# A change to a kernel

A Trainium2 kernel in raw Bass. Each change is traced through the code before it is run; then its result is given, and at the end why.

## The inputs

From the reference program:

~~~python
kernel_name = 'mk_perceiver_d1_seqx_r2_0635d6'
~~~

The reference program's inputs, by name, type and shape:

~~~text
x: float32 [32, 32, 1024]
ctx_512: float32 [32, 257, 256]
L0_xattn_Wq: float32 [1024, 1024]
L0_xattn_Wkv_expand: float32 [2048, 256]
L0_xattn_Wout: float32 [1024, 1024]
L0_attn_nu_log: float32 [128]
L0_attn_theta_log: float32 [128]
L0_attn_B_re: float32 [128, 1024]
L0_attn_B_im: float32 [128, 1024]
L0_attn_C_re: float32 [1024, 128]
L0_attn_C_im: float32 [1024, 128]
L0_attn_D: float32 [1024]
L0_ffn_in_gamma: float32 [1024]
L0_ffn_in_beta: float32 [1024]
L0_ffn_agg_w: float32 [1024, 1024]
L0_ffn_agg_b: float32 [1024]
L0_ffn_pn_gamma: float32 [1024]
L0_ffn_pn_beta: float32 [1024]
L0_ffn_d1_w: float32 [1024, 4096]
L0_ffn_d1_b: float32 [4096]
L0_ffn_d2_w: float32 [4096, 1024]
L0_ffn_d2_b: float32 [1024]
L0_ffn_bc_w: float32 [1024, 1024]
L0_ffn_bc_b: float32 [1024]
L0_ffn_gate_w: float32 [1024, 1024]
L0_ffn_gate_b: float32 [1024]
L0_ffn_out_gamma: float32 [1024]
L0_ffn_out_beta: float32 [1024]
~~~

## The kernel

This version passes the check below. Parts that the changes do not touch are left out, as marked.

~~~python
from contextlib import ExitStack
import concourse.bass as bass
from concourse import mybir
F32 = mybir.dt.float32
I32 = mybir.dt.int32
ALU = mybir.AluOpType
ACT = mybir.ActivationFunctionType
AX = mybir.AxisListType
P = 128
BANK = 512
TWO_PI = 6.283185307179586
MASKED = -1.0e38
LN_EPS = 1e-5
FFN_EPS = 1e-6
class Count:
    def __init__(self, sem):
        self.sem, self.n, self.term = sem, 0, 0
    def one(self, instruction, by=1):
        instruction.then_inc(self.sem, by)
        self.n += by
        return self.term + self.n
    def enter(self, turn, per_turn):
        self.start, self.per_turn, self.term = self.n, per_turn, turn * per_turn
    def leave(self, turns):
        assert self.n - self.start == self.per_turn, (self.n - self.start, self.per_turn)
        self.n, self.term = self.start + turns * self.per_turn, 0
def build(nc, x, xT, ctxT_d, wkT_d, wvT_d, wqT_d, woT_d, bT_d, cT_d, nu_log, theta_log, Dskip,
          in_gamma, in_beta, agg_w, agg_b, pn_gamma, pn_beta, d1_w, d1_b, d2_w, d2_b,
          bc_w, bc_b, gate_w, gate_b, out_gamma, out_beta, out):
    NB, SQ, D = x.shape
    L = 256
    HEADS = 16
    HD = D // HEADS
    KD, KL = D // P, L // P
    BT = P // SQ
    G = NB // BT
    TG = G // 2
    NST = nu_log.shape[0]
    HID = 4 * D
    NJ = 4
    W4 = D // NJ
    H4 = HID // NJ
    STEPS = 4
    assert SQ == 32 and P == NST and L == 2 * P and W4 == 256 and H4 == 2 * BANK and TG * P == BANK
    x_t = x.rearrange("b s d -> (b s) d").rearrange("(g p) d -> g p d", p=P)
    out_t = out.rearrange("b s d -> (b s) d").rearrange("(g p) d -> g p d", p=P)
    with ExitStack() as ctx:
        mem = ctx.enter_context(nc.sbuf_tensor("mem", [P, 53200], F32))
        ps = ctx.enter_context(nc.psum_tensor("ps", [P, 8 * BANK], F32))
        top = [0]
        def take(cols, at=None):
            lo = top[0] if at is None else at
            if at is None:
                top[0] += cols
            assert lo + cols <= 53200, lo + cols
            return mem[:, lo:lo + cols]
        def shaped(ap, **dims):
            return ap.rearrange("p (" + " ".join(dims) + ") -> p " + " ".join(dims), **dims)
        SLOT = 2 * D
        R_WQ = 0
        R_WKV = KD * D
        R_O = R_WKV + KL * 2 * D
        R_WO = R_O + G * D
        R_BC = R_WO + KD * D
        R_T = R_BC + 4 * D
# ... lines 66 to 78 left out
        R_U = R_T + 8 * D
# ... lines 80 to 83 left out
        QUAD, TOK = KD // 2, 2 * P
# ... lines 85 to 101 left out
        R_STATE = top[0]
        state = [shaped(take(2 * BT * 48), c=2, b=BT, t=48) for _ in range(2)]
        stmp = shaped(take(2 * P), c=2, b=BT, t=SQ)
        R_H = top[0]
        hT = shaped(take(2 * P), c=2, b=BT, t=SQ)
        R_SKIP = top[0]
# ... lines 108 to 140 left out
        ones = take(P)
        causal = take(SQ)
        group_mask = take(NJ)
        small = take(176)
        mvz = shaped(take(2 * G), g=G, c=2)
        zscale = take(G)
        zshift = take(G)
        mv8 = shaped(take(2 * G), g=G, c=2)
        veps8 = take(G)
        rs8 = take(G)
        power8 = take(G)
        tT = shaped(take(2 * P), c=2, m=P)
        ring = [take(SLOT, R_T + (1 + i) * SLOT) for i in range(3)]
        resident = [take(SLOT, R_WKV + i * SLOT) for i in range(2)] + [take(SLOT, R_O + i * SLOT) for i in range(4)] \
            + [take(SLOT, R_WO + i * SLOT) for i in range(4)] \
            + [take(SLOT, R_BC), take(SLOT, R_U + 6 * D), take(SLOT, R_BC + SLOT), take(SLOT, R_U + 2 * D)]
        bc_slot = resident[0:2] + resident[6:8]
        RING, RES = len(ring), len(resident)
        assert R_STATE + 2 * 2 * BT * 48 + 2 * P == R_U + 8 * D
        D1P = 2 * KD
        D2P = HID // P // 2
        PIECES = D1P + D2P
        assert (PIECES - RES) % RING == 0
        s6 = shaped(small[:, 0:12], a=2, c=6)
        mv = small[:, 12:14]
        veps = small[:, 14:15]
        rstd = small[:, 15:16]
        power = small[:, 16:17]
        mx = small[:, 17:33]
        rs = small[:, 33:49]
        ri = small[:, 49:65]
        ssm = small[:, 65:85]
        apow = shaped(small[:, 85:100], l=5, c=3)
        gam = small[:, 100:101]
        s6x = shaped(small[:, 160:172], a=2, c=6)
        mvx = small[:, 172:174]
        s6f = small[:, 101:107]
        s24 = shaped(small[:, 107:131], j=NJ, c=6)
        ssmk = small[:, 131:133]
        powers8 = small[:, 133:141]
        half = small[:, 141:142]
        scratch = small[:, 142:143]
        vz = small[:, 144:152]
        t_sum = [small[:, 152 + e:153 + e] for e in range(2)]
        t_nm = [small[:, 154 + e:155 + e] for e in range(2)]
        t_ssd = [small[:, 156 + e:157 + e] for e in range(2)]
        t_rs = [small[:, 158 + e:159 + e] for e in range(2)]
        x2_d = nc.dram_tensor("x2_spill", [G, P, D], F32, kind="Internal").ap()
        gate_d = nc.dram_tensor("gate_spill", [G, P, D], F32, kind="Internal").ap()
        def bank(i, cols=BANK):
            return ps[:, i * BANK:i * BANK + cols]
        TA, TB = bank(0), bank(1)
        def sem(name):
            return ctx.enter_context(nc.semaphore(name))
        const_ready = sem("const_ready")
        warm_ready = sem("warm_ready")
        ssm_in = sem("ssm_in")
        gam_ready = sem("gam_ready")
        ssm_pool = sem("ssm_pool")
        ssm_act = sem("ssm_act")
        ssm_arg = sem("ssm_arg")
        dve_chain = sem("dve_chain")
        pool_chain = sem("pool_chain")
        ctx_in = [sem(f"ctx_in{g}") for g in range(2)]
        wk_in = [sem(f"wk_in{h}") for h in range(4)]
        wv_in = sem("wv_in")
        xs_in = [sem(f"xs_in{g}") for g in range(2)]
        xT_in = [sem(f"xT_in{g}") for g in range(2)]
        wq_in = [sem(f"wq_in{q}") for q in range(4)]
        wo_in = sem("wo_in")
        b_in, c_in = sem("b_in"), sem("c_in")
        c_negated = sem("c_negated")
        state_zero = sem("state_zero")
        mean_diag, mean_full, xc_ready = sem("mean_diag"), sem("mean_full"), sem("xc_ready")
        v8_ready, rs_ready = sem("v8_ready"), sem("rs_ready")
        proj_full, proj_evac = sem("proj_full"), sem("proj_evac")
        wq_sums, x_sums = sem("wq_sums"), sem("x_sums")
        q_full, q_read = sem("q_full"), sem("q_read")
        first_copied = sem("first_copied")
        probs_zero = sem("probs_zero")
        x_loaded = sem("x_loaded")
        dskip_loaded = sem("dskip_loaded")
        a_full, a_free = sem("a_full"), sem("a_free")
        b_full, b_free = sem("b_full"), sem("b_free")
        var_ready = sem("var_ready")
        rstd_ready = sem("rstd_ready")
        o_full, o_evac = sem("o_full"), sem("o_evac")
        s_full, s_read = sem("s_full"), sem("s_read")
        shifted_ready = sem("shifted_ready")
        exp_ready = sem("exp_ready")
        pT_ready = sem("pT_ready")
        y_full, y_read = sem("y_full"), sem("y_read")
        x1n_ready = sem("x1n_ready")
        xd_ready = sem("xd_ready")
        bu_full, bu_evac = sem("bu_full"), sem("bu_evac")
        h_ready = sem("h_ready")
        c_full, c_read = sem("c_full"), sem("c_read")
        par_loaded = sem("par_loaded")
        gbias_loaded, dbias_loaded = sem("gbias_loaded"), sem("dbias_loaded")
        gw_loaded = sem("gw_loaded")
        slot_in = [sem(f"slot_in{i}") for i in range(RING)]
        slot_used = sem("slot_used")
        res_wkv, res_o, res_wo = sem("res_wkv"), sem("res_o"), sem("res_wo")
        res_one = {r: sem(f"res_one{r}") for r in range(9, RES)}
        zv_ready, zr_ready = sem("zv_ready"), sem("zr_ready")
        st_in, st_full = sem("st_in"), sem("st_full")
        tn_ready = sem("tn_ready")
        z_ready = sem("z_ready")
        hsum_ready, hid_ready = sem("hsum_ready"), sem("hid_ready")
        g_full, g_read = sem("g_full"), sem("g_read")
        tanh_ready = sem("tanh_ready")
        x2_stored = sem("x2_stored")
        agg_loaded, agg_full = sem("agg_loaded"), sem("agg_full")
        old_loaded, zx_loaded = sem("old_loaded"), sem("zx_loaded")
        pick_ready, hl_ready, cl_full = sem("pick_ready"), sem("hl_ready"), sem("cl_full")
        bc_in, bc_full = [sem(f"bc_in{i}") for i in range(4)], sem("bc_full")
        gate_stored = sem("gate_stored")
        gate_in, x2_in = ([sem(f"{name}{i}") for i in range(G)] for name in ("gate_in", "x2_in"))
        gamma_ready = sem("gamma_ready")
        bc_ready = sem("bc_ready")
        tail_in = sem("tail_in")
        bb_full, bb_read = sem("bb_full"), sem("bb_read")
        sum_ready, nm_ready, ssd_ready, rs_done, c_ready = (sem(n) for n in ("sum_ready", "nm_ready", "ssd_ready", "rs_done", "c_ready"))
        xb_full = sem("xb_full")
        fin_ready = sem("fin_ready")
        xd_half, bzero = sem("xd_half"), sem("bzero")
        zshift_ready = sem("zshift_ready")
        passed_dve, passed_pe = sem("passed_dve"), sem("passed_pe")
        out_done = sem("out_done")
        block = ctx.enter_context(nc.Block())
        K0, V0, K1, V1, PROJ = 0, KD, 2 * KD, 3 * KD, 4 * KD
        NP = KD // 2
        P1, P6, P7, P5, P2, P4, P3 = range(1, 8)
        U2, U3, C22, U4, C11, C21, C12 = range(1, 8)
        Q_END = 7 * 2 * NP
        def q_bank(p, product):
            return bank((1, 2, 3, 0)[(7 * p + product - P1) % 4], TOK)
        def score_bank(t, e):
            if t < TG:
                return bank(4 + 2 * (t // 2) + e)[:, t % 2 * TOK:(t % 2 + 1) * TOK]
            return bank((4 if t == TG + 1 else 6) + e, TOK)
        RESIDENT_Q = [2, 4, 5, 8, 9, 12, 14, 16, 18, 20, 22, 24, 27, 29]
        STREAMED_Q = [q for q in range(PIECES) if q not in RESIDENT_Q]
        AGG = KD // 2
        OLD = G - 2
        FIRST = [8, 42, 66, 96, 123]
        GAPS = [(2, 0, 1)] + [(2, 2, 1)] * (STEPS - 1)
        HID_A, HID_B = 11, 18
        def gates_after(step, q):
            first = FIRST[step] + sum(GAPS[step])
            return first + (q + 1) * (FIRST[step + 1] - first) // PIECES
        def half_done(step, q):
            u = gates_after(step, q)
            return divmod(u // KD - 1, 2) if u % KD == 0 and u != gates_after(step, q - 1) else None
        def used_to(step, q):
            assert q in STREAMED_Q
            return AGG - 1 + step * len(STREAMED_Q) + STREAMED_Q.index(q) + 1
        def piece_source(q):
            return d1_w[q] if q < D1P else d2_w[q - D1P]
        def as_piece(slot, q):
            return shaped(slot, j=NJ, n=BANK) if q < D1P else shaped(slot, j=2, n=D)
        @block.sync
        def _(sp):
            sp.dma_start(ctxT[0], ctxT_d[0]).then_inc(ctx_in[0], 16)
            sp.dma_start(x_all[:, 0:TG, :], x_t[0:TG].rearrange("g p d -> p g d")).then_inc(xs_in[0], 16)
            sp.dma_start(wvT, wvT_d).then_inc(wv_in, 16)
            sp.dma_start(xcT[0], xT[0]).then_inc(xT_in[0], 16)
            for q in range(2):
                sp.dma_start(wqT[:, q], wqT_d[q]).then_inc(wq_in[q], 16)
            sp.dma_start(x_all[:, TG:G, :], x_t[TG:G].rearrange("g p d -> p g d")).then_inc(xs_in[1], 16)
            for q in range(2, 4):
                sp.dma_start(wqT[:, q], wqT_d[q]).then_inc(wq_in[q], 16)
            sp.dma_start(xcT[1], xT[1]).then_inc(xT_in[1], 16)
            sp.dma_start(ctxT[1], ctxT_d[1]).then_inc(ctx_in[1], 16)
            for name, w in (("in_g", in_gamma), ("in_b", in_beta), ("agg_b", agg_b), ("pn_g", pn_gamma),
                            ("pn_b", pn_beta), ("d2_b", d2_b), ("bc_b", bc_b)):
                for j in range(NJ):
                    sp.dma_start(packed[name][32 * j:32 * j + 32, :],
                                 w[None, j * W4:(j + 1) * W4].broadcast_to([32, W4])).then_inc(par_loaded, 16)
            sp.wait_ge(q_full, Q_END)
            sp.dma_start(woT, woT_d).then_inc(wo_in, 16)
            sp.dma_start(bT, bT_d).then_inc(b_in, 16)
            sp.wait_ge(q_read, Q_END)
            sp.dma_start(dskip, Dskip[None, :].broadcast_to([P, D])).then_inc(dskip_loaded, 16)
            sp.wait_ge(proj_full, PROJ)
            sp.dma_start(cT, cT_d).then_inc(c_in, 16)
            def load_resident(r, signal):
                sp.dma_start(as_piece(resident[r], RESIDENT_Q[r]), piece_source(RESIDENT_Q[r])).then_inc(signal, 16)
            sp.wait_ge(s_full, G)
            sp.dma_start(x_in, x_t[0, :, :]).then_inc(x_loaded, 16)
            sp.dma_start(gate_bias, gate_b[None, :].broadcast_to([P, D])).then_inc(gbias_loaded, 16)
            sp.dma_start(shaped(ring[0], j=2, n=D), agg_w[0]).then_inc(slot_in[0], 16)
            def store_x2(g):
                sp.wait_ge(c_read, 2 * g + 3)
                sp.dma_start(x2_d[g, :, :], x2).then_inc(x2_stored, 16)
            def next_x(g):
                sp.wait_ge(y_read, 2 * g)
                sp.dma_start(x_in, x_t[g, :, :]).then_inc(x_loaded, 16)
            next_x(1)
            sp.wait_ge(o_full, 2 * G)
            for m in (1, 2):
                sp.dma_start(shaped(ring[m], j=2, n=D), agg_w[m]).then_inc(slot_in[m], 16)
            sp.dma_start(gw, gate_w).then_inc(gw_loaded, 16)
            for r in range(2):
                load_resident(r, res_wkv)
            for i in range(1, G // 2):
                next_x(2 * i)
                store_x2(2 * i - 2)
                next_x(2 * i + 1)
                store_x2(2 * i - 1)
                sp.wait_ge(y_full, 4 * i)
                load_resident(1 + i, res_o)
            sp.wait_ge(y_full, 2 * G)
            sp.dma_start(agg_last, agg_w[AGG - 1]).then_inc(agg_loaded, 16)
            load_resident(5, res_o)
            for r in (6, 7, 8):
                load_resident(r, res_wo)
            store_x2(G - 2)
            sp.wait_ge(xd_ready, G)
            for j in range(NJ):
                sp.dma_start(d1_bias[32 * j:32 * j + 32, :],
                             d1_b[None, j * H4:(j + 1) * H4].broadcast_to([32, H4])).then_inc(dbias_loaded, 16)
            sp.wait_ge(bu_full, G)
            load_resident(10, res_one[10])
            def load_bc(n):
                sp.dma_start(shaped(bc_slot[n], j=2, n=D), bc_w[n]).then_inc(bc_in[n], 16)
            m = AGG - 1
            for step in range(STEPS):
                for q in STREAMED_Q:
                    sp.wait_ge(slot_used, m - RING + 1)
                    sp.dma_start(as_piece(ring[m % RING], q), piece_source(q)).then_inc(slot_in[m % RING], 16)
                    m += 1
                    if step == 0 and q == 3:
                        sp.wait_ge(agg_full, 1)
                        load_resident(9, res_one[9])
                    if step == 0 and q == 15:
                        sp.wait_ge(h_ready, G)
                        load_resident(11, res_one[11])
                    if step == 0 and q == 7:
                        sp.wait_ge(c_full, 2 * G)
                        store_x2(G - 1)
                    if step == 0 and q == 21:
                        load_resident(12, res_one[12])
                    if step == 0 and q == 10:
                        sp.wait_ge(x2_stored, 16 * G)
                        sp.wait_ge(zv_ready, 2)
                        load_resident(13, res_one[13])
                    if step == STEPS - 1 and q == 10:
                        load_bc(0)
            for n in range(1, AGG):
                load_bc(n)
            sp.dma_start(t_gamma, out_gamma[None, :].broadcast_to([P, D])).then_inc(tail_in, 16)
            sp.dma_start(t_beta, out_beta[None, :].broadcast_to([P, D])).then_inc(tail_in, 16)
            def bring_back(t):
                if t < G - 1:
                    sp.wait_ge(gate_stored, 16 * (t + 2))
                    sp.dma_start(gate_back[:, t, :], gate_d[t, :, :]).then_inc(gate_in[t], 16)
                sp.dma_start(x_back[:, t, :], x2_d[t, :, :]).then_inc(x2_in[t], 16)
            for t in range(2):
                bring_back(t)
            sp.wait_ge(slot_used, used_to(STEPS - 1, PIECES - 1))
            for t in range(2, 4):
                bring_back(t)
            sp.wait_ge(bc_full, 1)
            for t in range(4, G):
                bring_back(t)
            for t in range(G):
                sp.wait_ge(fin_ready, 2 * t + 2)
                sp.dma_start(out_t[t, :, :], x_back[:, t, :]).then_inc(out_done, 16)
            sp.wait_ge(out_done, 16 * G)
        @block.gpsimd
        def _(pool):
            chain = Count(pool_chain)
            def then(instruction):
                pool.wait_ge(pool_chain, chain.one(instruction))
            def ones_where_zero(ap, base, pattern, fill=1.0):
                return nc.gpsimd.affine_select(out=ap, in_=ap, compare_op=ALU.not_equal, fill=fill, base=base,
                                               pattern=pattern, channel_multiplier=1)
            then(nc.gpsimd.memset(ident, 0.0))
            then(ones_where_zero(ident, 0, [[-1, P]]))
            then(nc.gpsimd.memset(power8, -0.5))
            nc.gpsimd.memset(ones, 1.0).then_inc(const_ready, 1)
            quad = shaped(probsT[:, 0, :], j=BT, k=SQ)
            then(nc.gpsimd.memset(quad, 0.0))
            then(nc.gpsimd.affine_select(out=quad, in_=quad, compare_op=ALU.is_ge, fill=MASKED, base=0,
                                         pattern=[[-SQ, BT], [-1, SQ]], channel_multiplier=1))
            for j in range(BT):
                then(nc.gpsimd.tensor_copy(causal[32 * j:32 * j + 32, :], quad[32 * j:32 * j + 32, j, :]))
            then(nc.gpsimd.memset(power, -0.5))
            then(nc.gpsimd.memset(powers8, -0.5))
            then(nc.gpsimd.memset(half, 0.5))
            nc.gpsimd.memset(group_mask, 0.0).then_inc(const_ready, 1)
            def power_of(dst, src, exponent):
                return nc.gpsimd.tensor_tensor(dst, src, exponent, ALU.pow)
            for g in range(2):
                tiles = slice(g * TG, (g + 1) * TG)
                pool.wait_ge(v8_ready, g + 1)
                power_of(rs8[:, tiles], veps8[:, tiles], power8[:, tiles]).then_inc(rs_ready, 1)
            pool.wait_ge(const_ready, 2)
# ... lines 440 to 449 left out
            def residual(g, xd=xd):
                pool.wait_ge(var_ready, g + 1)
                power_of(rstd, veps, power).then_inc(rstd_ready, 1)
                if xd is not xd_last and g:
                    pool.wait_ge(c_read, 2 * g + 1)
                if g == 0:
                    pool.wait_ge(dskip_loaded, 16)
                pool.wait_ge(x1n_ready, g + 1)
                nc.gpsimd.tensor_tensor(xd, x1n, dskip, ALU.mult).then_inc(xd_half, 1)
                pool.wait_ge(xd_half, g + 1)
                nc.gpsimd.tensor_tensor(xd, xd, x1, ALU.add).then_inc(xd_ready, 1)
# ... lines 461 to 473 left out
            def deviation(n):
                pool.wait_ge(var_ready, n)
                power_of(rstd, veps, power).then_inc(rstd_ready, 1)
# ... lines 477 to 496 left out
        def _(act):
            A = Count(a_free)
            def copy(dst, src):
                return nc.scalar.activation(dst, src, ACT.Copy)
            def bank_a(dst, src=None):
                act.wait_ge(a_full, A.term + A.n + 1)
                A.one(copy(dst, shaped(TA, k=4, n=P) if src is None else src))
            for h in range(4):
                act.dma_start(wkT[:, h], wkT_d[h]).then_inc(wk_in[h], 16)
            act.dma_start(ssm[:, 0:1], nu_log[:, None]).then_inc(ssm_in, 16)
            act.dma_start(ssm[:, 1:2], theta_log[:, None]).then_inc(ssm_in, 16)
            def projected(p, dst):
                act.wait_ge(proj_full, p + 1)
                copy(dst, bank(p % 3)).then_inc(proj_evac, 1)
            def keys(p):
                if p == K1:
                    act.wait_ge(s_full, TG)
                projected(p, kT[:, p % KD, :])
            def values(p):
                if p == V1:
                    act.wait_ge(o_full, 2 * TG)
                t, n = divmod(p % KD, 2)
                projected(p, v[:, t, n * BANK:(n + 1) * BANK])
            def first_product(p):
                act.wait_ge(q_full, 7 * p + P1)
                if p:
                    act.wait_ge(q_read, 7 * (p - 1) + C11)
                copy(q_first, q_bank(p, P1)).then_inc(first_copied, 1)
            def exponentials(t):
                act.wait_ge(shifted_ready, t + 1)
                if t % TG == 0:
                    act.wait_ge(rs_ready, t // TG + 1)
                nc.scalar.activation(soft[(t + 1) % 3], soft[(t + 1) % 3], ACT.Exp, scale=rs8[:, t:t + 1]).then_inc(exp_ready, 1)
            def attended(t):
                for n in range(2):
                    act.wait_ge(o_full, 2 * t + n + 1)
                    copy(oT[:, t, :, 64 * n:64 * n + 64], shaped(bank(4 + n), k=KD, t=64)).then_inc(o_evac, 1)
# ... lines 534 to 577 left out
            def bu(g):
                act.wait_ge(bu_full, g + 1)
                for c in range(2):
                    last = nc.scalar.activation(state[0][:, c, :, 16:16 + SQ],
                                                shaped(bank(6)[:, c * P:(c + 1) * P], b=BT, t=SQ),
                                                ACT.Copy, scale=gam)
                last.then_inc(bu_evac, 1)
# ... lines 585 to 596 left out
            def z_load(t, turned):
                act.wait_ge(b_full, turned)
                act.dma_start(zst, x2_d[t, :, :]).then_inc(zx_loaded, 16)
            def z_norm(t):
                act.wait_ge(zx_loaded, 16 * t + 16)
                act.wait_ge(zshift_ready, 1 if t < OLD else 2)
                nc.scalar.activation(zst, zst, ACT.Identity, scale=zscale[:, t:t + 1], bias=zshift[:, t:t + 1])\
                    .then_inc(z_ready, 1)
            def tanh(t, tile):
                act.wait_ge(g_read, 2 * t + 4)
                nc.scalar.activation(tile, tile, ACT.Tanh, scale=0.5).then_inc(tanh_ready, 1)
            def half_gate(step, q):
                t, n = half_done(step, q)
                if n == 0:
                    if t + 1 < G:
                        z_norm(t + 1)
                    return
                if t + 1 < G:
                    bank_a(zT[:, 0:4, :])
                if t + 2 < G:
                    z_load(t + 2, G + t + 2 + step + (1 if q >= HID_B else 0))
                tanh(t, gate_out)
                act.wait_ge(tanh_ready, t + 1)
                act.dma_start(gate_d[t, :, :], gate_out).then_inc(gate_stored, 16)
            def gelu(step, i):
                act.wait_ge(hsum_ready, 2 * step + i + 1)
                part = hid[:, i * BANK:(i + 1) * BANK]
                nc.scalar.activation(part, part, ACT.Gelu).then_inc(hid_ready, 1)
            def thought():
                bank_a(tT, shaped(TA[:, 0:2 * P], c=2, m=P))
# ... lines 627 to 662 left out
        def _(dve):
            chain = Count(dve_chain)
            B = Count(b_free)
            def then(instruction):
                dve.wait_ge(dve_chain, chain.one(instruction))
            def bank_b(dst, src=None):
                dve.wait_ge(b_full, B.term + B.n + 1)
                B.one(nc.vector.tensor_copy(dst, shaped(TB, k=4, n=P) if src is None else src))
            def settled():
                dve.sem_inc(passed_dve, 1)
            def norm(dst, src, n):
                dve.wait_ge(rstd_ready, n + 1)
                return nc.vector.tensor_scalar(dst, src, mv[:, 0:1], rstd, ALU.subtract, ALU.mult)
            col = [ssm[:, i:i + 1] for i in range(20)]
            ts, tt, stt = nc.vector.tensor_scalar, nc.vector.tensor_tensor, nc.vector.scalar_tensor_tensor
# ... lines 678 to 709 left out
            def tile_stats(t):
                if t % TG == 0:
                    dve.wait_ge(xs_in[t // TG], 16)
                for i in range(2):
                    ins = nc.vector.bn_stats(s6[:, i, :], x_all[:, t, i * BANK:(i + 1) * BANK])
                    chain.one(ins) if i == 0 else then(ins)
                settled()
                then(nc.vector.bn_aggr(mv8[:, t, :], s6))
            def mean_diagonals(g):
                tiles = slice(g * TG, (g + 1) * TG)
                ts(veps8[:, tiles], mv8[:, tiles, 1], LN_EPS, float(HD), ALU.add, ALU.mult).then_inc(v8_ready, 1)
                if g:
                    dve.wait_ge(mean_full, g)
                for t in range(TG):
                    last = ts(diag[:, t, :], ident, mv8[:, g * TG + t, 0:1], None, ALU.mult)
                last.then_inc(mean_diag, 1)
            def centre(g, ks):
                dve.wait_ge(mean_full, g + 1)
                dve.wait_ge(xT_in[g], 16)
                for k in ks:
                    tt(xcT[g][:, k, :], xcT[g][:, k, :], bank((3, 6)[g]), ALU.subtract).then_inc(xc_ready, 1)
            def wq_s12(p):
                w, (s1, s2, s4) = wqT[:, p], wq_sum[p]
                dve.wait_ge(wq_in[p], 16)
                tt(s1, w[:, lo, P:2 * P], w[:, hi, P:2 * P], ALU.add).then_inc(wq_sums, 1)
                dve.wait_ge(wq_sums, 4 * p + 1)
                tt(s2, s1, w[:, lo, 0:P], ALU.subtract).then_inc(wq_sums, 1)
            def wq_s34(p):
                w, (s1, s2, s4) = wqT[:, p], wq_sum[p]
                tt(w[:, lo, P:2 * P], w[:, lo, 0:P], w[:, lo, P:2 * P], ALU.subtract).then_inc(wq_sums, 1)
                dve.wait_ge(wq_sums, 4 * p + 2)
                tt(s4, w[:, hi, 0:P], s2, ALU.subtract).then_inc(wq_sums, 1)
            def x_t1(g):
                dve.wait_ge(xc_ready, KD * (g + 1))
                if g:
                    dve.wait_ge(q_full, 7 * (NP - 1) + P1)
                tt(x_sum[g][0], xcT[g][:, lo, late], xcT[g][:, lo, early], ALU.subtract).then_inc(x_sums, 1)
            def x_t2(g):
                dve.wait_ge(x_sums, 4 * g + 1)
                if g:
                    dve.wait_ge(q_full, 7 * (NP - 1) + P7)
                tt(x_sum[g][1], xcT[g][:, hi, late], x_sum[g][0], ALU.subtract).then_inc(x_sums, 1)
            def x_t3(g):
                tt(xcT[g][:, lo, late], xcT[g][:, hi, late], xcT[g][:, lo, late], ALU.subtract).then_inc(x_sums, 1)
            def x_t4(g):
                dve.wait_ge(x_sums, 4 * g + 2)
                if g:
                    dve.wait_ge(q_full, 7 * (NP - 1) + P2)
                tt(x_sum[g][2], xcT[g][:, hi, early], x_sum[g][1], ALU.subtract).then_inc(x_sums, 1)
            def u2(p):
                dve.wait_ge(first_copied, p + 1)
                dve.wait_ge(q_full, 7 * p + P6)
                if p:
                    dve.wait_ge(q_read, 7 * p)
                tt(q_u2, q_first, q_bank(p, P6), ALU.add).then_inc(q_read, 1)
            def u3(p):
                dve.wait_ge(q_full, 7 * p + P7)
                dve.wait_ge(q_read, 7 * p + U2)
                tt(q_u3, q_u2, q_bank(p, P7), ALU.add).then_inc(q_read, 1)
            def quarter22(p):
                dve.wait_ge(q_full, 7 * p + P5)
                dve.wait_ge(q_read, 7 * p + U3)
                tt(qT[:, NP + p % NP, late], q_u3, q_bank(p, P5), ALU.add).then_inc(q_read, 1)
            def u4(p):
                tt(q_u2, q_u2, q_bank(p, P5), ALU.add).then_inc(q_read, 1)
            def quarter11(p):
                dve.wait_ge(q_full, 7 * p + P2)
                tt(qT[:, p % NP, early], q_first, q_bank(p, P2), ALU.add).then_inc(q_read, 1)
            def quarter21(p):
                dve.wait_ge(q_full, 7 * p + P4)
                tt(qT[:, NP + p % NP, early], q_u3, q_bank(p, P4), ALU.add).then_inc(q_read, 1)
            def quarter12(p):
                dve.wait_ge(q_full, 7 * p + P3)
                dve.wait_ge(q_read, 7 * p + U4)
                tt(qT[:, p % NP, late], q_u2, q_bank(p, P3), ALU.add).then_inc(q_read, 1)
            def shifted(t):
                dve.wait_ge(s_full, t + 2 - t % 2 if t < TG else t + 1)
                sc = soft[(t + 1) % 3]
                if t >= 3:
                    dve.wait_ge(pT_ready, t - 2)
                mask = causal[:, None, :].broadcast_to([P, HEADS // 2, SQ])
                for e in range(2):
                    ins = tt(sc[:, e::2, :], shaped(score_bank(t, e), h=HEADS // 2, k=SQ), mask, ALU.add)
                    chain.one(ins) if e == 0 else ins.then_inc(s_read, 1)
                dve.wait_ge(s_read, t + 1)
                then(nc.vector.reduce_max(mx, sc, axis=AX.X))
                tt(sc, sc, mx[:, :, None].broadcast_to([P, HEADS, SQ]), ALU.subtract)\
                    .then_inc(shifted_ready, 1)
            def weights(t):
                sc = soft[(t + 1) % 3]
                dve.wait_ge(exp_ready, t + 1)
                then(nc.vector.reduce_sum(rs, sc, axis=AX.X))
                then(nc.vector.reciprocal(ri, rs))
                then(tt(sc, sc, ri[:, :, None].broadcast_to([P, HEADS, SQ]), ALU.mult))
            def turned_weights(t):
                sc = soft[(t + 1) % 3]
                if t == 0:
                    dve.wait_ge(probs_zero, 1)
                if t:
                    dve.wait_ge(o_full, 2 * t)
                for j in range(BT):
                    r = slice(32 * j, 32 * j + 32)
                    last = nc.vector.transpose(probsT[r, :, 32 * j:32 * j + SQ], sc[r].rearrange("p h k -> p (h k)"))
                last.then_inc(pT_ready, 1)
# ... lines 814 to 913 left out
            def residual(g, n):
# ... lines 915 to 924 left out
                if n == 0:
                    chain.one(ins)
                    return
                then(ins)
                settled()
# ... lines 930 to 933 left out
            def level(l):
                s, src, dst = 2 ** l, state[l % 2], state[(l + 1) % 2]
                a, b, nb = (apow[:, l, i:i + 1] for i in range(3))
                now, old = slice(16, 16 + SQ), slice(16 - s, 16 - s + SQ)
                to = dst[:, :, :, now] if l < 4 else hT
                then(stt(stmp.rearrange("p c b t -> p (c b) t"),
                         src.rearrange("p c b t -> p (c b) t")[:, :, old], a,
                         src.rearrange("p c b t -> p (c b) t")[:, :, now], ALU.mult, ALU.add))
                chain.one(stt(to[:, 0], src[:, 1, :, old], nb, stmp[:, 0], ALU.mult, ALU.add))
                ins = stt(to[:, 1], src[:, 0, :, old], b, stmp[:, 1], ALU.mult, ALU.add)
                then(ins) if l < 4 else ins.then_inc(h_ready, 1)
            def recurrence(g):
                dve.wait_ge(bu_evac, g + 2)
                for l in range(5):
                    level(l)
            def last_weights():
                nc.vector.memset(last_weight[:, 0, SQ - 1:SQ], 1.0)
                then(nc.vector.memset(last_weight[:, 1, SQ - 1:SQ], 0.0))
                for l in range(5):
                    s = 2 ** l
                    near, far = slice(SQ - s, SQ), slice(SQ - 2 * s, SQ - s)
                    a, b, nb = (apow[:, l, i:i + 1] for i in range(3))
                    re, im = last_weight[:, 0], last_weight[:, 1]
                    then(ts(last_weight[:, :, far], last_weight[:, :, near], a, None, ALU.mult))
                    chain.one(stt(re[:, far], im[:, near], nb, re[:, far], ALU.mult, ALU.add))
                    then(stt(im[:, far], re[:, near], b, im[:, far], ALU.mult, ALU.add))
            def last_state():
                dve.wait_ge(bu_evac, G + 1)
                u = state[0].rearrange("p c b t -> p (c b) t")[:, :, 16:16 + SQ]
                shape = [P, 2, 2 * BT, SQ]
                then(tt(last_product, u[:, None, :, :].broadcast_to(shape),
                        last_weight[:, :, None, :].broadcast_to(shape), ALU.mult))
                then(nc.vector.reduce_sum(last_sum.rearrange("p w c b -> p (w c b)"),
                                          last_product.rearrange("p w m t -> p (w m) t"), axis=AX.X))
                new = slice(NB - BT, NB)
                tt(h_last[:, 0, new], last_sum[:, 0, 0], last_sum[:, 1, 1], ALU.subtract).then_inc(hl_ready, 1)
                tt(h_last[:, 1, new], last_sum[:, 0, 1], last_sum[:, 1, 0], ALU.add).then_inc(hl_ready, 1)
            def add_half(g, n, xd, at):
                h = slice(n * BANK, (n + 1) * BANK)
                dve.wait_ge(c_full, 2 * g + n + 1)
                tt(x2[:, h], xd[:, h], bank(at + n), ALU.add).then_inc(c_read, 1)
            def state_stats(g):
                dve.wait_ge(c_read, 2 * g + 3)
                settled()
                for i in range(2):
                    ins = nc.vector.bn_stats(s6x[:, i, :], x2[:, i * BANK:(i + 1) * BANK])
                    chain.one(ins) if i == 0 else then(ins)
                settled()
                then(nc.vector.bn_aggr(mvx, s6x))
                chain.one(nc.vector.tensor_copy(mvz[:, g, :], mvx))
            def add_states(g, first):
                dve.wait_ge(xd_ready, g + 1)
                if not first:
                    dve.wait_ge(x2_stored, 16 * g)
                for n in range(2):
                    add_half(g, n, xd, 4)
                state_stats(g)
            def z_variances(lo, hi):
                dve.wait_ge(dve_chain, chain.n)
                ts(vz[:, lo:hi], mvz[:, lo:hi, 1], LN_EPS, None, ALU.add).then_inc(zv_ready, 1)
            def z_shifts(lo, hi, n):
                dve.wait_ge(zr_ready, n)
                then(tt(zshift[:, lo:hi], mvz[:, lo:hi, 0], zscale[:, lo:hi], ALU.mult))
                ts(zshift[:, lo:hi], zshift[:, lo:hi], -1.0, None, ALU.mult).then_inc(zshift_ready, 1)
# ... lines 998 to 1037 left out
            def row_stats(src, factor, eps):
                then(nc.vector.bn_stats(s6f, src))
                st_n.one(tt(s24, s6f[:, None, :].broadcast_to([P, NJ, 6]),
                            group_mask[:, :, None].broadcast_to([P, NJ, 6]), ALU.mult))
                dve.wait_ge(st_full, st_n.n)
                settled()
                then(nc.vector.bn_aggr(mv, bank(7)[:, 0:24]))
                ts(veps, mv[:, 1:2], factor, eps, ALU.mult, ALU.add).then_inc(var_ready, 1)
            def row_norm(src, gamma, beta, n):
                then(stt(tn, src, mv[:, 0:1], gamma, ALU.subtract, ALU.mult))
                dve.wait_ge(rstd_ready, n + 1)
                stt(tn, tn, rstd, beta, ALU.mult, ALU.add).then_inc(tn_ready, 1)
# ... lines 1050 to 1060 left out
            def gate_sum(t, n):
                h = slice(n * BANK, (n + 1) * BANK)
                to = gate_out if t < G - 1 else gate_back[:, t, :]
                dve.wait_ge(g_full, 2 * t + n + 1)
                if n == 0 and t < G - 1:
                    dve.wait_ge(gate_stored, 16 * t + 16)
                tt(to[:, h], bank(4 + n), gate_bias[:, h], ALU.add).then_inc(g_read, 1)
            def hidden_sum(step, i):
                h = slice(i * BANK, (i + 1) * BANK)
                dve.wait_ge(slot_used, used_to(step, (i + 1) * KD - 1))
                tt(hid[:, h], bank(2 + i), d1_bias[:, h], ALU.add).then_inc(hsum_ready, 1)
            def half_gate(step, q):
                t, n = half_done(step, q)
                gate_sum(t, n)
                if n and t + 1 < G:
                    bank_b(zT[:, 4:8, :])
            dve.wait_ge(gbias_loaded, 16)
# ... lines 1078 to 1111 left out
            def gated(t, n):
                h = slice(n * BANK, (n + 1) * BANK)
                if n == 0:
                    dve.wait_ge(gate_in[t], 16) if t < G - 1 else dve.wait_ge(tanh_ready, G)
                dve.wait_ge(bb_full, 2 * t + n + 1)
                stt(gate_back[:, t, h], gate_back[:, t, h], 1.0, bank(2 + 2 * (t % 2) + n), ALU.add, ALU.mult)\
                    .then_inc(bb_read, 1)
            def summed(t):
                dve.wait_ge(x2_in[t], 16)
                dve.wait_ge(bb_read, 2 * t + 2)
                if t >= 2:
                    dve.wait_ge(nm_ready, t - 1)
                stt(gate_back[:, t, :], x_back[:, t, :], zscale[:, t:t + 1], gate_back[:, t, :], ALU.mult, ALU.add,
                    accum_out=t_sum[t % 2]).then_inc(sum_ready, 1)
            def minus_mean(t):
                dve.wait_ge(sum_ready, t + 1)
                if t >= 2:
                    dve.wait_ge(ssd_ready, t - 1)
                    dve.wait_ge(c_ready, t - 1)
                ts(t_nm[t % 2], t_sum[t % 2], -1.0 / D, None, ALU.mult).then_inc(nm_ready, 1)
            def centred(t):
                dve.wait_ge(nm_ready, t + 1)
                if t >= 2:
                    dve.wait_ge(fin_ready, 2 * t - 2)
                stt(t_c[t % 2], gate_back[:, t, :], t_nm[t % 2], t_gamma, ALU.add, ALU.mult).then_inc(c_ready, 1)
            def finish(t):
                dve.wait_ge(rs_done, t + 1)
                dve.wait_ge(c_ready, t + 1)
                for n in range(2):
                    h = slice(n * BANK, (n + 1) * BANK)
                    dve.wait_ge(xb_full, 2 * t + n + 1)
                    stt(x_back[:, t, h], t_c[t % 2][:, h], t_rs[t % 2], bank((0, 6)[t % 2] + n), ALU.mult, ALU.add)\
                        .then_inc(fin_ready, 1)
# ... lines 1145 to 1161 left out
        def _(pe):
            A, B = Count(a_full), Count(b_full)
            def four(fulls, free, dst, blocks):
                if not (isinstance(fulls.term, int) and fulls.term + fulls.n == 0):
                    pe.wait_ge(free, fulls.term + fulls.n)
                for i, b in enumerate(blocks):
                    last = nc.tensor.transpose(dst[:, i * P:(i + 1) * P], b, ident)
                fulls.one(last)
            def bank_a(*blocks):
                four(A, a_free, TA, blocks)
            def bank_b(*blocks):
                four(B, b_free, TB, blocks)
            def cols(ap, *ks):
                return [ap[:, k * P:(k + 1) * P] for k in ks]
            def product(dst, lhsTs, rhss):
                for k, (l, r) in enumerate(zip(lhsTs, rhss)):
                    last = nc.tensor.matmul(dst, l, r, start=(k == 0), stop=(k == len(lhsTs) - 1))
                return last
            def free_bank(p):
                if p >= 3:
                    pe.wait_ge(proj_evac, p - 2)
            def keys(p):
                c, g = p % KD, p // K1
                if c % 2 == 0:
                    pe.wait_ge(wk_in[c // 2], 16)
                if c == 0:
                    pe.wait_ge(ctx_in[g], 16)
                free_bank(p)
                product(bank(p % 3), [wkT[:, c // 2, k, (c % 2) * P:(c % 2 + 1) * P] for k in range(KL)],
                        [ctxT[g][:, k, :] for k in range(KL)]).then_inc(proj_full, 1)
            def values(p):
                t, n = divmod(p % KD, 2)
                g = p // V1
                if p == V0:
                    pe.wait_ge(wv_in, 16)
                free_bank(p)
                product(bank(p % 3), [ctxT[g][:, k, t * P:(t + 1) * P] for k in range(KL)],
                        [wvT[:, k, n * BANK:(n + 1) * BANK] for k in range(KL)]).then_inc(proj_full, 1)
            def quarter_product(to, w, xs):
                for k in range(QUAD):
                    last = nc.tensor.matmul(to, w[:, k, :], xs[:, k, :], start=k == 0, stop=k == QUAD - 1)
                last.then_inc(q_full, 1)
            def q1(p):
                c, g = p % NP, p // NP
                if g == 0:
                    pe.wait_ge(wq_in[c], 16)
                if c == 0:
                    pe.wait_ge(xc_ready, KD * g + QUAD)
                pe.wait_ge(q_read, 7 * (p - 1) + U4) if p else pe.wait_ge(proj_evac, K1 - 2)
                quarter_product(q_bank(p, P1), wqT[:, c, lo, 0:P], xcT[g][:, lo, early])
            def q6(p):
                c, g = p % NP, p // NP
                pe.wait_ge(wq_sums, 4 * c + 2)
                pe.wait_ge(x_sums, 4 * g + 2)
                pe.wait_ge(q_read, 7 * (p - 1) + C11) if p else pe.wait_ge(proj_evac, K1 - 1)
                quarter_product(q_bank(p, P6), wq_sum[c][1], x_sum[g][1])
            def q7(p):
                c, g = p % NP, p // NP
                pe.wait_ge(wq_sums, 4 * c + 3)
                pe.wait_ge(x_sums, 4 * g + 3)
                if p:
                    pe.wait_ge(q_read, 7 * (p - 1) + C21)
                quarter_product(q_bank(p, P7), wqT[:, c, lo, P:2 * P], xcT[g][:, lo, late])
            def q5(p):
                c, g = p % NP, p // NP
                pe.wait_ge(q_read, 7 * (p - 1) + C12) if p else pe.wait_ge(proj_evac, K1)
                quarter_product(q_bank(p, P5), wq_sum[c][0], x_sum[g][0])
            def q2(p):
                c, g = p % NP, p // NP
                pe.wait_ge(first_copied, p + 1)
                quarter_product(q_bank(p, P2), wqT[:, c, hi, 0:P], xcT[g][:, hi, early])
            def q4(p):
                c, g = p % NP, p // NP
                pe.wait_ge(x_sums, 4 * g + 4)
                pe.wait_ge(q_read, 7 * p + U2)
                quarter_product(q_bank(p, P4), wqT[:, c, hi, P:2 * P], x_sum[g][2])
            def q3(p):
                c, g = p % NP, p // NP
                pe.wait_ge(wq_sums, 4 * c + 4)
                pe.wait_ge(q_read, 7 * p + U3)
                quarter_product(q_bank(p, P3), wq_sum[c][2], xcT[g][:, hi, late])
            def means(g):
                pe.wait_ge(mean_diag, g + 1)
                nc.tensor.matmul(bank((3, 6)[g]), ones, diag.rearrange("p t n -> p (t n)"), start=True, stop=True)\
                    .then_inc(mean_full, 1)
            def score(t, cs=range(KD)):
                for c in cs:
                    pe.wait_ge(q_read, 7 * (NP * (t // TG) + c % NP + 1))
                    if t >= TG:
                        pe.wait_ge(proj_evac, K1 + c + 1)
                    for e in range(2):
                        for j in range(BT):
                            r, q = slice(64 * e, 64 * e + HD), slice(t % TG * P + 32 * j, t % TG * P + 32 * j + SQ)
                            last = nc.tensor.matmul(score_bank(t, e)[32 * j:32 * j + SQ, c * SQ:(c + 1) * SQ],
                                                    qT[r, c, q], kT[r, c, q], start=True, stop=True)
                    if c == KD - 1:
                        last.then_inc(s_full, 1)
            def score_all(c):
                for t in range(TG):
                    score(t, [c])
            def weighted(t):
                pe.wait_ge(pT_ready, t + 1)
                pe.wait_ge(proj_evac, (V0 if t < TG else V1) + 2 * (t % TG) + 2)
                if t:
                    pe.wait_ge(o_evac, 2 * t)
# ... lines 1267 to 1289 left out
            def rest(p):
                q5(p)
                q2(p)
                q4(p)
                q3(p)
# ... lines 1295 to 1355 left out
            def project(g, n, ks=range(KD)):
                if n == 0 and ks[0] == 0:
                    pe.wait_ge(o_evac, 2 * g + 2)
                if g and ks[0] == 0:
                    pe.wait_ge(y_read, 2 * g - 1 + n)
                for k in ks:
                    last = nc.tensor.matmul(bank(2 + n), oT[:, g, k, :], woT[:, k, n * BANK:(n + 1) * BANK],
                                            start=(k == 0), stop=(k == KD - 1))
                if ks[-1] == KD - 1:
                    last.then_inc(y_full, 1)
# ... lines 1366 to 1406 left out
            def transpose_x1n(g):
                pe.wait_ge(x1n_ready, g + 1)
                bank_a(*cols(x1n, 0, 1, 2, 3))
                bank_b(*cols(x1n, 4, 5, 6, 7))
            def inputs(g):
                pe.wait_ge(bu_evac, g + 1)
                for c in range(2):
                    for k in range(KD):
                        if c == 0 and k == 0:
                            pe.wait_ge(a_free, A.n)
                        if c == 0 and k == 4:
                            pe.wait_ge(b_free, B.n)
                        last = nc.tensor.matmul(bank(6)[:, c * P:(c + 1) * P], bT[:, c, k, :], x1nT[:, k, :],
                                                start=(k == 0), stop=(k == KD - 1))
                last.then_inc(bu_full, 1)
            def outputs(g, first, at=4):
                pe.wait_ge(h_ready, g + 1)
                for n in range(2):
                    if not first:
                        pe.wait_ge(c_read, 2 * g + n)
                    product(bank(at + n), [hT[:, c].rearrange("p b t -> p (b t)") for c in range(2)],
                            [cT[:, c, n * BANK:(n + 1) * BANK] for c in range(2)]).then_inc(c_full, 1)
# ... lines 1429 to 1449 left out
            def z_transposes(t):
                pe.wait_ge(z_ready, t + 1)
                bank_a(*cols(zst, 0, 1, 2, 3))
                bank_b(*cols(zst, 4, 5, 6, 7))
                turned[t] = (A.n, B.n)
            def gates(count):
                for _ in range(count):
                    t, u = divmod(gate_next[0], 2 * KD)
                    n, k = divmod(u, KD)
                    gate_next[0] += 1
                    if u == 0:
# ... lines 1461 to 1468 left out
                    if k == KD - 1:
                        last.then_inc(g_full, 1)
                    if u == 2 * KD - 1 and t + 1 < G:
                        z_transposes(t + 1)
            def stats(n):
                pe.wait_ge(st_in, n)
                nc.tensor.matmul(bank(7)[:, 0:24], same_row, small[:, 107:131], start=True, stop=True)\
                    .then_inc(st_full, 1)
            def transposed_thought(n):
                pe.wait_ge(tn_ready, n)
                bank_a(*cols(tn, 0, 1))
                return A.n
            def streamed(m):
                pe.wait_ge(slot_in[m % RING], 16 * (m // RING + 1))
            def rows_product(n, chunks):
                for c in range(2):
                    k = 2 * n + c
                    for j in range(NJ):
                        last = nc.tensor.matmul(bank(6)[32 * j:32 * j + 32, 0:W4],
                                                tT[:, k % 2, 32 * (k // 2):32 * (k // 2) + 32],
                                                chunks[:, c, j * W4:(j + 1) * W4],
                                                start=(k == 0), stop=(k == KD - 1))
                return last
            def last_tokens():
                def rows(j):
                    return bank(6)[32 * j:32 * j + 32, 0:W4]
                pe.wait_ge(pick_ready, 1)
                pe.wait_ge(bu_evac, G + 1)
# ... lines 1497 to 1527 left out
            for step in range(STEPS):
# ... lines 1529 to 1536 left out
                for q in range(PIECES):
# ... lines 1538 to 1545 left out
                    if q in RESIDENT_Q:
                        if step == 0 and q in arrival:
                            pe.wait_ge(*arrival[q])
                        piece = as_piece(resident[RESIDENT_Q.index(q)], q)
                    else:
                        streamed(m)
                        piece = as_piece(ring[m % RING], q)
                        m += 1
                    if q < D1P:
                        i, k = divmod(q, KD)
                        if step == 0 and k == 0:
                            pe.wait_ge(c_read, 2 * G + i)
                        for j in range(NJ):
                            last = nc.tensor.matmul(bank(2 + i)[32 * j:32 * j + 32, :],
                                                    tT[:, k % 2, 32 * (k // 2):32 * (k // 2) + 32],
                                                    piece[:, j, :], start=(k == 0), stop=(k == KD - 1))
                    else:
                        c, jp = divmod(q - D1P, 2)
                        if c == 0 and jp == 0:
                            pe.wait_ge(a_free, first_half)
                        if c == H4 // P // 2 and jp == 0:
                            pe.wait_ge(b_free, second_half)
                        for jj in range(2):
                            j = 2 * jp + jj
                            for n in range(NJ):
                                last = nc.tensor.matmul(bank(6)[32 * n:32 * n + 32, 0:W4],
                                                        hidT[:, c, 32 * j:32 * j + 32],
                                                        piece[:, jj, n * W4:(n + 1) * W4],
                                                        start=(c == 0 and j == 0), stop=(q == PIECES - 1 and jj == 1))
                    if q not in RESIDENT_Q:
                        used.one(last)
                    gates(gates_after(step, q) - gates_after(step, q - 1))
            gates(2)
            turned_thought = transposed_thought(STEPS + 2)
# ... lines 1580 to 1588 left out
            def broadcast(t):
                for n in range(2):
                    if t >= 2:
                        pe.wait_ge(bb_read, 2 * t - 3 + n)
                    nc.tensor.matmul(bank(2 + 2 * (t % 2) + n), spread[:, t, :],
                                     bcast.rearrange("p j n -> p (j n)")[:, n * BANK:(n + 1) * BANK],
                                     start=True, stop=True).then_inc(bb_full, 1)
            def skipped(t):
                pe.wait_ge(x2_in[t], 16)
                for n in range(2):
                    h = slice(n * BANK, (n + 1) * BANK)
                    if t >= 2:
                        pe.wait_ge(fin_ready, 2 * t - 3 + n)
                    to = bank((0, 6)[t % 2] + n)
                    nc.tensor.matmul(to, ident, x_back[:, t, h], start=True, stop=False)
                    nc.tensor.matmul(to, ident, t_beta[:, h], start=False, stop=True).then_inc(xb_full, 1)
# ... lines 1605 to 1612 left out
_LAID = ["L0_attn_nu_log", "L0_attn_theta_log", "L0_attn_D",
# ... lines 1614 to 1616 left out
def kernel(**inputs):
# ... lines 1618 to 1626 left out
    def rows(w, *split):
        return w.reshape(-1, 128, *split)
    laid = {
        "x": x,
# ... lines 1631 to 1648 left out
    for name, a in laid.items():
        a = _np.ascontiguousarray(a)
        arrays[f"in_{name}_dram"] = a
        args.append(nc.dram_tensor(f"in_{name}_dram", a.shape, _mybir.dt.from_np(a.dtype), kind="ExternalInput").ap())
    args.append(nc.dram_tensor("out_0_dram", x.shape, _mybir.dt.float32, kind="ExternalOutput").ap())
    build(nc, *args)
    r = _run(nc, [arrays], core_ids=[0])
    return r.results[0]["out_0_dram"]
~~~

## The check

Each version is built for the chip and then run in the instruction-level simulator with its race detector on. The run must end, and the outputs must be finite and agree with the reference within bounds. A version can fail by a data race, a semaphore race, a deadlock, NaN or inf, wrong values, a read of memory that it has not written, or a refusal by the build. The simulator fills memory that was never written with NaN and refuses most reads of bytes that still belong to an earlier tile.

## Change 1, to the kernel above

~~~diff
--- before.py
+++ after.py
@@ -283,7 +283,7 @@
         STREAMED_Q = [q for q in range(PIECES) if q not in RESIDENT_Q]
         AGG = KD // 2
         OLD = G - 2
-        FIRST = [8, 42, 66, 96, 123]
+        FIRST = [8, 48, 72, 96, 123]
         GAPS = [(2, 0, 1)] + [(2, 2, 1)] * (STEPS - 1)
         HID_A, HID_B = 11, 18
         def gates_after(step, q):
~~~

### Trace

1. The diff has one hunk. `FIRST` goes from `[8, 42, 66, 96, 123]` to `[8, 48, 72, 96, 123]`. It feeds `gates_after` and `half_done`. Through these it sets where PE issues gate matmuls (banks 4 and 5, `g_full`), where DVE calls `gate_sum` (`g_read`), and where ACT calls `z_norm`, `z_load` and `tanh` (`z_ready`, `zx_loaded`, `tanh_ready`). No buffer, shape or operand changes.

2. Constants. `W4 == 256` gives D = 1024 and KD = 8. `TG * P == BANK` gives TG = 4 and G = 8. D1P = 16, and D2P = 4096/128/2 = 16, so PIECES = 32. Gate units number 2·8·8 = 128. A half-tile closes at each multiple of 8.

3. Rates, from `first + (q + 1) * (FIRST[step + 1] - first) // PIECES`. Before the change, the four steps ran 11 to 42 (31 units over 32 pieces), 47 to 66 (19), 71 to 96 (25) and 101 to 123 (22). After it they run 11 to 48 (37), 53 to 72 (19), 77 to 96 (19) and 101 to 123 (22). Step 0 now has more units than pieces, so some pieces issue two.

4. Do the gaps between steps jump a multiple of 8? The unit ranges are 48 to 53, 72 to 77 and 96 to 101. Their starting multiples are reached at q = 31 of the previous step, and none is passed inside a gap. For 48, q = 30 gives 11 + 31·37//32 = 11 + 35 = 46 and q = 31 gives 48, so `u != gates_after(step, q - 1)` holds. For 72, q = 30 gives 53 + 18 = 71 and q = 31 gives 72. The gaps close without a fault.

5. Does step 0 ever jump a multiple? With n = q + 1, the value is 11 + n + 5n//32. It rises by two at n = 7, 13, 20, 26 and 32.
   - n = 5 gives 16, half (0,1).
   - n = 6 gives 17 and n = 7 gives 19; 18 is passed, harmlessly.
   - n = 12 gives 24, half (1,0); n = 13 gives 26.
   - n = 19 gives 32, half (1,1); n = 20 gives 34.
   - n = 25 gives 11 + 25 + 3 = 39, and n = 26 gives 11 + 26 + 4 = 41. The value 40 is never returned.
   - n = 32 gives 48, half (2,1).

   So `u % KD == 0` never holds for 40, which is half (t, n) = (2, 0). The old rate was below one per piece and returned every integer.

6. What PE does at q = 25: `gates(gates_after(step, q) - gates_after(step, q - 1))` is `gates(2)`. It issues units 39 and 40 (zero-based) by its own counter `gate_next`, and raises `g_full` at `k == KD - 1` for half (2,0). PE is therefore not missing anything; the consumers are keyed on `half_done`.

7. What the consumers lose. Both `half_gate` functions start with `t, n = half_done(step, q)`, and no q of step 0 yields (2,0). DVE omits `gate_sum(2, 0)`, one `g_read` increment. ACT omits the `n == 0` branch, `z_norm(t + 1)` = `z_norm(3)`, one `z_ready` increment. Their call sites are in left-out lines; a call for q = 25 would unpack `None`, so only a guarded call fits code that builds.

8. Does something else supply the increment? `z_ready` is raised in the printed code only by `z_norm`. The further calls by `half_gate` come at (3,0), unit 56, in step 1. After tiles 0, 1 and 2 the count is 3.

9. PE at the end of q = 31, step 0: `gates(2)` issues units 46 and 47 (zero-based). Unit 47 gives u == 15 of tile 2, so `if u == 2 * KD - 1 and t + 1 < G: z_transposes(t + 1)` runs with t + 1 = 3. It meets `pe.wait_ge(z_ready, t + 1)`, that is `z_ready >= 4`. The value is 3, so PE stops.

10. Can ACT get further and raise it? At half (2,1) ACT runs `bank_a(zT[:, 0:4, :])`, which waits for an `a_full` count produced by the blocked `z_transposes(3)`. Past that stands `tanh(2)`, waiting `g_read >= 2·2 + 4 = 8`, which is also one short. DVE does `gate_sum(2, 1)`, then `bank_b(zT[:, 4:8, :])` waits for `b_full` from the same blocked transposes. `z_norm(4)` lies behind these on ACT. The three engines wait in a cycle.

11. Other shifted places. `z_load` for (1,1) is now at q = 18 instead of q = 21. `q >= HID_B` with HID_B = 18 is true both times, so its argument 8+1+2+0+1 = 12 is unchanged. The (0,1) load stays below HID_B with argument 10. Could unread bank 4 be overwritten before the stop? The first units of tile 3 would do that, and they follow `z_transposes(3)`, where PE is already held. No race is met on this route.

12. Weighing. The skipped multiple 40 is arithmetic, independent of schedule. It leaves `z_ready` at 3 against a wait for 4, with ACT and DVE waiting on PE. A builder assertion on these counts appears in no printed line. The forecast is a hang at the end of step 0's pieces.

Verdict before the run: it deadlocks (chance of passing: 3 in 100).

### Result

The version failed with a data race.

~~~text
RaceCondition: Single-core race (core 0)
WRITE(mem) without proper synchronization with prior op READ(mem) that updates gate_stored to 48, but this WRITE only waited on gate_stored >= 32. The prior op is SDMA packets on HWDGE queue of Activation (qActDynamicHW) engines 0,1,2,3,4,5,6,7,8,9,10,11,12,13,14,15 (#15 on engine 0).
Prior Instruction I-822 : ACT DMACopy wait:S[tanh_ready]>=2 out=[dt.float32@gate_spill_set+131072:[[1024, 128], [1, 1024]]] in=[dt.float32@mem_set+46080:[[53200, 128], [1, 1024]]] queue=qActDynamicHW mode=Copy oob_is_err=True cce_op=AluOpType.bypass single_packet=False ant_dge_precooked=True  update:S[gate_stored]+=16
Current Instruction I-2048 : DVE TensorTensor wait:S[g_full]>=6 out=[dt.float32@mem_set+46592:[[53200, 128], [1, 512]]] in=[dt.float32@ps_set+2560:[[4096, 128], [1, 512]], dt.float32@mem_set+33280:[[53200, 128], [1, 512]]] op=AluOpType.add  update:S[g_read]++1
~~~

## Trying a fix

Step 5 found it: half (2,0) is skipped. `gate_sum(2, 1)` therefore runs (`g_full` >= 6) writing `gate_out`, without the `gate_stored` >= 48 wait of `gate_sum(2, 0)`; ACT's store of tile 1 may still be reading. `half_done` must recognise crossed multiples; its callers then keep the new `FIRST`.

~~~diff
--- before.py
+++ after.py
@@ -292,5 +292,5 @@
         def half_done(step, q):
             u = gates_after(step, q)
-            return divmod(u // KD - 1, 2) if u % KD == 0 and u != gates_after(step, q - 1) else None
+            return divmod(u // KD - 1, 2) if u // KD != gates_after(step, q - 1) // KD else None
         def used_to(step, q):
             assert q in STREAMED_Q
~~~

The step from 39 to 41 now yields (2,0), which restores both the `gate_stored` wait and `z_norm(3)`. Every earlier closing keeps its piece, and no gap crosses a multiple. The risk is the order at q = 18: halves (1,1), (3,1) and (5,0) now close exactly at `HID_B`, while the order of the hidden transposes against `half_gate` rests on left-out lines. Their order likely agrees with `q >= HID_B`, so a pass is expected. Chance of passing: 82 in 100.

The patched version passed the check.

The run confirms that noticing a crossed multiple restores the calls for half (2,0) with the new `FIRST` kept whole, and that q = 18 brings no fault; the order there was a guess at left-out lines. The patched version was not run on a chip. This cures the fault: the wait returns together with the missing sum and `z_norm(3)`. It adds no other order, and no printed line has the same slip.

## Why change 1 failed

A trigger that tests a counter for an exact multiple works only while the counter returns that multiple. A completion wait placed inside the triggered call disappears with the call. The rule comes from `u % KD == 0` and from `if n == 0 and t < G - 1`, which puts the wait in the first half only.

Before the change, step 0 spread 31 units over 32 pieces, so 40 was returned and `gate_sum(2, 0)` waited for the store before either half was written.

A chip would be harmed too: the DVE write may overtake the store's read, half (2,0) is never summed, and by the printed waits PE would hang at `z_ready` 4 (not run).

The trace in hindsight. Steps 5 and 6 found the skip. Step 7 went wrong: it counted what the skipped `gate_sum(2, 0)` fails to increment, `g_read`, but not what it fails to wait for, `dve.wait_ge(gate_stored, 16 * t + 16)`. Step 10 then let DVE run `gate_sum(2, 1)` without asking which wait protects `gate_out` from the DMA that reads it.

Step 11 asked only about bank 4 and wrongly closed with "No race is met on this route". PE's unit 47 raises the last `g_full` count before `z_transposes(3)` blocks, so the unordered write is met before the hang. The printed `act.dma_start(gate_d[t, :, :], gate_out)` and the `n == 0` guard show this. The deadlock in steps 9 and 10 is consistent with the printed waits, but the race stopped the run first; the patched version lacks it because `gate_sum(2, 0)` and `z_norm(3)` are called again.

To carry over. When a change of rate lets a counter step over the exact multiple that triggers a call, list the waits inside the skipped call as well as its increments, and check the buffers those waits guard before following the missing increments to a hang.
